# A change to a kernel

A Trainium2 kernel in raw Bass. Each change is traced through the code before it is run; then its result is given, and at the end why.

## The inputs

From the reference program:

~~~python
kernel_name = 'mk_adaln_d4_jaxref_r8_b0dc43'
~~~

The reference program's inputs, by name, type and shape:

~~~text
L0_attn_x: float32 [16, 256, 128]
L0_attn_w_qkv: float32 [128, 384]
L0_attn_w_out: float32 [128, 128]
L0_attn_bandha_gate: float32 [16, 8]
L0_ffn_gate_w: float32 [64, 128]
L0_ffn_gate_bias: float32 [64]
L0_ffn_w_gate: float32 [64, 128, 64]
L0_ffn_w_up: float32 [64, 128, 64]
L0_ffn_w_down: float32 [64, 64, 128]
L0_c: float32 [16, 128]
L0_wmod: float32 [128, 768]
L1_attn_Wq: float32 [128, 256]
L1_attn_Wk: float32 [128, 256]
L1_attn_Wv: float32 [128, 256]
L1_attn_Wo: float32 [256, 128]
L1_attn_lambda_q1: float32 [16, 8]
L1_attn_lambda_k1: float32 [16, 8]
L1_attn_lambda_q2: float32 [16, 8]
L1_attn_lambda_k2: float32 [16, 8]
L1_attn_rms_scale: float32 [16]
L1_ffn_Wfc_s: float32 [128, 512]
L1_ffn_bfc_s: float32 [512]
L1_ffn_Wproj_s: float32 [512, 128]
L1_ffn_bproj_s: float32 [128]
L1_ffn_Wr: float32 [128, 8]
L1_ffn_Wfc: float32 [8, 128, 512]
L1_ffn_bfc: float32 [8, 512]
L1_ffn_Wproj: float32 [8, 512, 128]
L1_ffn_bproj: float32 [8, 128]
L1_c: float32 [16, 128]
L1_wmod: float32 [128, 768]
L2_attn_Wq: float32 [128, 128]
L2_attn_bq: float32 [128]
L2_attn_Wk: float32 [8, 128]
L2_attn_Wv: float32 [8, 128]
L2_attn_bv: float32 [8]
L2_attn_Wo: float32 [128, 128]
L2_attn_bo: float32 [128]
L2_ffn_g1: float32 [128]
L2_ffn_g2: float32 [128]
L2_ffn_wq: float32 [128, 128]
L2_ffn_wk: float32 [128, 32]
L2_ffn_wv: float32 [128, 32]
L2_ffn_wo: float32 [128, 128]
L2_ffn_gate: float32 [128, 4]
L2_ffn_w1: float32 [4, 128, 384]
L2_ffn_w2: float32 [4, 384, 128]
L2_ffn_w3: float32 [4, 128, 384]
L2_c: float32 [16, 128]
L2_wmod: float32 [128, 768]
L3_attn_ln1_w: float32 [128]
L3_attn_ln1_b: float32 [128]
L3_attn_wq: float32 [128, 128]
L3_attn_bq: float32 [128]
L3_attn_wk: float32 [128, 128]
L3_attn_bk: float32 [128]
L3_attn_wv: float32 [128, 128]
L3_attn_bv: float32 [128]
L3_attn_wo: float32 [128, 128]
L3_attn_bo: float32 [128]
L3_attn_ln2_w: float32 [128]
L3_attn_ln2_b: float32 [128]
L3_attn_fc_w: float32 [128, 512]
L3_attn_fc_b: float32 [512]
L3_attn_proj_w: float32 [512, 128]
L3_attn_proj_b: float32 [128]
L3_ffn_w_router: float32 [8, 128]
L3_ffn_w1: float32 [8, 128, 176]
L3_ffn_w2: float32 [8, 176, 128]
L3_ffn_w3: float32 [8, 128, 176]
L3_c: float32 [16, 128]
L3_wmod: float32 [128, 768]
~~~

## The kernel

This version passes the check below. Parts that the changes do not touch are left out, as marked.

~~~python
from contextlib import ExitStack
import numpy as np
import concourse.bass as bass
from concourse import mybir
P = 128
F32 = mybir.dt.float32
BF16 = mybir.dt.bfloat16
ALU = mybir.AluOpType
ACT = mybir.ActivationFunctionType
AX = mybir.AxisListType.X
NB, T, D = 16, 256, 128
NTOK = NB * T
HD = 8
NEG = -1.0e30
PAIRS = [(0, 0), (0, 1), (1, 0), (0, 2), (2, 0), (1, 1)]
ROWS = HD * len(PAIRS)
MAX0 = ROWS
FREE = 65
C_ID, C_MEAN, C_TRI, C_COS, C_SIN = 0, 128, 256, 384, 640
# ... lines 20 to 63 left out
        self.bank = [ctx.enter_context(nc.psum_tensor(f"bank{i}", [P, 512], F32)) for i in range(8)]
        self.ID = self.CST[:, C_ID:C_ID + P]
        self.MEAN = self.CST[:, C_MEAN:C_MEAN + P]
    def sb(self, name, shape, dt=F32, ctx=None):
        return (ctx or self.ctx).enter_context(self.nc.sbuf_tensor(name, shape, dt))
# ... lines 69 to 72 left out
def start_phase(c, x_in):
# ... lines 74 to 76 left out
    with ExitStack() as ctx:
# ... lines 78 to 122 left out
        def _(v):
# ... lines 124 to 130 left out
            for n, j in enumerate((2, 5)):
# ... lines 132 to 135 left out
                v.tensor_scalar(SG[:, :, n, :], SG[:, :, n, :], -1.0, None, ALU.add).then_inc(sign_done, 1)
# ... lines 137 to 139 left out
            for j in (1, 4):
                v.tensor_scalar(c.MOD[:, :, j, :], c.MOD[:, :, j, :], 1.0, None, ALU.add).then_inc(mod_done, 1)
# ... lines 142 to 172 left out
        self.sem, self.base, self.per = sem, 0, 1
    def value(self, b, k=None):
        return b * self.per + (self.base + (self.per if k is None else k))
def after(eng, signal, b, k=None):
    value = signal.value(b, k)
    if not isinstance(value, int) or value > 0:
        eng.wait_ge(signal.sem, value)
# ... lines 180 to 190 left out
def attention_phase(c, cfg):
    nc, bank = c.nc, c.bank
    NH, HK, HV, VW = cfg["NH"], cfg["HK"], cfg["HV"], cfg["VW"]
    causal, rope, diff = cfg["causal"], cfg.get("rope"), cfg.get("diff")
    centered, eps = cfg["centered"], cfg["eps"]
    R = NH // 16
    KR = HD * min(HK, 16)
    QK = 2 if rope else R
    U = NH // 16
# ... lines 200 to 205 stand in the diff
    R2 = cfg["CW"] // P
    OW = VW + 1
    kof = lambda h: h * HK // NH
    vof = lambda h: h * HV // NH
    vslot = lambda h: vof(h) if PK == 1 else (h ^ 1 if HV == 16 else 2 * vof(h) + 1 - h % 2)
    head = lambda p: p if PK == 1 else p // 8 * 8 + 2 * (p % 4) + p // 4 % 2
    NC = 3 * P if causal else 4 * P
    SCALE = float(HD) ** -0.5
    l = cfg["layer"]
    SRC, DST = cfg["src"], cfg["dst"]
    with ExitStack() as ctx:
        sb = lambda name, shape, dt=F32: c.sb(cfg["name"] + name, shape, dt, ctx)
        QH = sb("QH", [KROWS, 3, NH, T], BF16)
# ... lines 219 to 232 stand in the diff
        RC = sb("RC", [P, 2, 4 * PK])
        CX = sb("CX", [P, 3, 2, cfg["CW"] // VW, VW])
        CTT = sb("CTT", [P, R2, T])
        TMP = sb("TMP", [P, T])
        WQ = sb("WQ", [P, (2 if rope else 1) * R * P])
        WK = sb("WK", [P, (2 if rope else 1) * (R * P if HK > 1 else HD)])
        WV = sb("WV", [P, SV * VW])
        WO = sb("WO", [P, R2, D])
        COL = sb("COL", [P, 4])
# ... lines 242 to 245 left out
        if diff:
# ... lines 247 to 249 left out
            CSQ = sb("CSQ", [P, 2, 16, VW])
# ... lines 251 to 254 left out
                      "ls_ready", "le_ready", "lam_ready"))
        rows_in, rows_ready = c.sem(cfg["name"][0:2] + "rows_in"), c.sem(cfg["name"][0:2] + "rows_ready")
# ... lines 257 to 272 stand in the diff
        for n, key in enumerate(("bq", "bo", "cscale", "gain")):
            loads.append((COL[:, n:n + 1], cfg.get(key) or "zero"))
# ... lines 275 to 278 left out
        if diff:
            loads += [(LQ[:, n, :, :].rearrange("p h d -> p (h d)"), f"lam{n}") for n in range(4)]
        NW = 16 * len(loads)
        if PK == 2:
            v_place = lambda j: VX[:, j, :, 1:3, 0:VW]
            v_source = bank[6][:, 0:2 * SV * VW].rearrange("p (m a d) -> p m a d", a=2, d=VW)
        else:
            v_place = lambda j: VX[:, j, :, 0, 0:VW]
            v_source = bank[6][:, 0:2 * SV * VW].rearrange("p (m d) -> p m d", d=VW)
        has = lambda stage, t: not isinstance(t, int) or 0 <= t + stage < NB
# ... lines 289 to 315 stand in the diff
        nc.disable_value_cache = True
        block = ctx.enter_context(nc.Block())
        @block.sync
        def _(sp):
            for dst, src in loads:
                sp.dma_start(dst, c.ins[src]).then_inc(w_in, 16)
# ... lines 322 to 328 stand in the diff
                    b, j = t + 2, (m + 2) % 3
                    for r in range(R):
                        after(sp, st_ready, b - 3)
                        for a, ready in enumerate((hi_ready, mid_ready, lo_ready)):
                            after(sp, ready, b, r + 1)
                            if r == a == 0:
                                for z in range(2):
                                    sp.dma_start(QH[MAX0 + z:MAX0 + z + 1, j, :, :], ZR[:, :]).then_inc(parts_sent[0].sem, 16)
                            for n, pair in enumerate(PAIRS):
                                rows = slice(HD * n, HD * n + HD)
                                if pair[0] == a:
                                    sp.dma_start(QH[rows, j, 16 * r:16 * r + 16, :], SPL[:, r, a, 0, :]).then_inc(parts_sent[r].sem, 16)
                                if pair[1] == a:
                                    sp.dma_start(KH[rows, j, 16 * r:16 * r + min(HK, 16), :], SPL[0:KR, r, a, 1, :]).then_inc(parts_sent[r].sem, 16)
            steps(sp, step)
        @block.gpsimd
        def _(pool):
# ... lines 346 to 348 left out
            pool.wait_ge(zeroed, 3)
            ones = VX[:, :, :, 1:3, VW:OW] if PK == 2 else VX[:, :, :, 1:2, 0:1]
# ... lines 351 to 364 stand in the diff
                        for r in range(R):
                            if h == L_SPLIT[r]:
                                after(pool, hi_ready, b, r + 1)
                                after(pool, lo_ready, b, r)
                                nc.gpsimd.tensor_tensor(RES[:, :, :], QKF[:, :, :], SPL[:, r, 0, :, :], ALU.subtract)\
                                    .then_inc(res_ready.sem, 1)
                                after(pool, mid_ready, b, r + 1)
                                nc.gpsimd.tensor_tensor(SPL[:, r, 2, :, :], RES[:, :, :], SPL[:, r, 1, :, :], ALU.subtract)\
# ... lines 373 to 379 left out
        def _(act):
# ... lines 381 to 383 left out
            if diff:
                act.wait_ge(ls_ready, 2)
                nc.scalar.activation(LE[:, :, :], LS[:, :, :], ACT.Exp).then_inc(le_ready, 1)
            def copy_set(b, s):
                after(act, pv_done, b, PK * (s + 1))
                after(act, t_ready, b, s - 1)
# ... lines 390 to 408 stand in the diff
                                act.wait_ge(vx_ones, 1)
                            after(act, pv_done, b - 3)
                            nc.scalar.copy(v_place((m + 2) % 3), v_source).then_inc(v_copied.sem, 1)
                        for r in range(R):
                            if h == L_SPLIT[r]:
# ... lines 414 to 431 stand in the diff
                            after(act, dif_ready, b)
                            nc.scalar.activation(CSQ[:, :, :, :], CX[:, (m - 1) % 3, :, :, :], ACT.Square).then_inc(csq_ready.sem, 1)
                        if h == L_CTT:
                            after(act, ctt_ready, b)
                            after(act, o_ready, b - 1)
                            nc.scalar.activation(CTT[:, :, :].rearrange("p r t -> p (r t)"), bank[7][:, 0:R2 * T], ACT.Identity,
                                                 scale=COL[:, 2:3] if diff else 1.0).then_inc(ctt_copied.sem, 1)
                    if has(0, t):
# ... lines 440 to 442 left out
                        nc.scalar.activation(PR[:, h % 8, :], bank[2 + h % 2][:, 0:NC], ACT.Exp, scale=SCALE)\
                            .then_inc(p_ready.sem, 1)
# ... lines 445 to 448 left out
        def _(pe):
# ... lines 450 to 453 left out
                pe.wait_ge(gate_ready, 1)
            def scores(b, j, h):
# ... lines 456 to 463 stand in the diff
                if causal:
                    pe.matmul(o[:, 0:P], q(0), k(0), start=True, stop=True)
                    pe.matmul(o[:, P:2 * P], q(1, FREE), k(0, FREE), start=True, stop=True)
                    mm = pe.matmul(o[:, 2 * P:3 * P], q(1), k(1), start=True, stop=True)
                else:
                    k = KH[0:FREE, j, kof(h), :]
                    pe.matmul(o[:, 0:T], q(0), k, start=True, stop=True)
                    mm = pe.matmul(o[:, T:2 * T], q(1), k, start=True, stop=True)
# ... lines 472 to 479 stand in the diff
                q = lambda n, rows=KROWS: QH[0:rows, j, h, n * P:(n + 1) * P]
                if causal:
                    pe.matmul(o[:, 0:P], k(0), q(0), start=True, stop=True)
                    pe.matmul(o[:, P:2 * P], k(0, FREE), q(1, FREE), start=True, stop=True)
                    mm = pe.matmul(o[:, 2 * P:3 * P], k(1), q(1), start=True, stop=True)
                else:
                    q = QH[0:FREE, j, h, :]
                    pe.matmul(o[:, 0:T], k(0), q, start=True, stop=True)
                    mm = pe.matmul(o[:, T:2 * T], k(1), q, start=True, stop=True)
                mm.then_inc(st_ready.sem, 1)
            def values(b, j, u):
# ... lines 491 to 494 left out
                for n in range(2):
                    for g in range(4):
# ... lines 497 to 502 left out
                        mm = pe.matmul(o, w, rhs, start=(a == 0 and n == 0), stop=(a == PK - 1 and n == 1), skip_group_check=True)
                mm.then_inc(pv_done.sem, 1)
            def turn(b, s):
                after(pe, ct_ready, b, s + 1)
                for n in range(2):
                    mm = pe.transpose(bank[7][:, n * P:(n + 1) * P], CTS[:, s % 2, n * P:(n + 1) * P], c.ID)
                mm.then_inc(t_ready.sem, 1)
# ... lines 510 to 516 stand in the diff
                        if h == L_VAR:
                            after(pe, v_copied, b - 1)
                            after(pe, sq_ready, b)
                            for n in range(2):
                                mm = pe.matmul(bank[6][:, T + n:T + n + 1], SQ[:, n * P:(n + 1) * P], c.MEAN[:, 0:1],
                                               start=True, stop=True)
                            mm.then_inc(var_ready.sem, 1)
                        if h == L_BC:
                            after(pe, dg_ready, b)
# ... lines 526 to 549 stand in the diff
                    if has(0, t):
                        scores_t(t, m, h)
                    if burst_at(h) and has(burst_at(h)[1], t):
                        u, back = burst_at(h)
                        values(t + back, (m + back) % 3, u)
# ... lines 555 to 569 stand in the diff
                        if h == L_CTT:
# ... lines 571 to 577 stand in the diff
                                for r in range(R2):
                                    src = CX[:, (m - 1) % 3, n, :, :].rearrange("p h d -> p (h d)")[:, r * P:(r + 1) * P]
                                    mm = pe.transpose(bank[7][:, r * T + n * P:r * T + (n + 1) * P], src, c.ID)
                            mm.then_inc(ctt_ready.sem, 1)
                        if h == L_OUT:
                            after(pe, ctt_copied, b)
# ... lines 584 to 602 stand in the diff
            def fill(j):
                if j == 0:
                    v.wait_ge(rows_in, 32)
                for rows in (slice(32, 64), slice(64, KROWS)):
                    for dst, src, n in ((QH, QC, NH), (KH, KC, HK)):
                        v.tensor_copy(dst[rows, j, :, :], src[rows, :].unsqueeze(1).to_broadcast([rows.stop - rows.start, n, T])).then_inc(rows_ready, 1)
            fill(0)
# ... lines 610 to 615 left out
            if diff:
                v.tensor_tensor(LQ[:, 0:4:2, :, :], LQ[:, 0:4:2, :, :], LQ[:, 1:4:2, :, :], ALU.mult).then_inc(ls_ready, 1)
                v.wait_ge(ls_ready, 1)
                v.tensor_reduce(LS[:, :, :], LQ[:, 0:4:2, :, :], AX, ALU.add).then_inc(ls_ready, 1)
                v.wait_ge(le_ready, 1)
                v.scalar_tensor_tensor(NLAM[:, :], LE[:, 1, :], -0.8, LE[:, 0, :], ALU.add, ALU.subtract).then_inc(lam_ready, 1)
                v.tensor_scalar(COL[:, 2:3], COL[:, 2:3], 1.0 - 0.8, None, ALU.mult).then_inc(lam_ready, 1)
                v.wait_ge(lam_ready, 2)
            def turned(b, j, s):
                after(v, t_ready, b, s + 1)
                o = bank[7][:, 0:T].rearrange("p (n g x) -> p n g x", n=2, g=4 * PK)
                after(v, cx_ready, b, s)
# ... lines 628 to 634 stand in the diff
                    return
                lam = NLAM[:, 2 * s:2 * s + 2].unsqueeze(1).to_broadcast([P, 2, 2])
                v.tensor_tensor(RC[:, :, 1:4:2], RC[:, :, 1:4:2], lam, ALU.mult).then_inc(dif_ready.sem, 1)
                after(v, dif_ready, b, 2 * s + 1)
                v.tensor_tensor(CX2[:, :, :, :], o[:, :, :, 0:VW], scale, ALU.mult).then_inc(cx_ready.sem, 1)
                after(v, cx_ready, b, s + 1)
# ... lines 641 to 647 stand in the diff
                                    negate=True).then_inc(s_used.sem, 1)
                else:
                    v.tensor_reduce(NMQ[:, :, h], bank[h % 2][:, 0:NC].rearrange("p (n k) -> p n k", n=2), AX, ALU.max,
                                    negate=True).then_inc(s_used.sem, 1)
            def step(t, m):
# ... lines 653 to 678 stand in the diff
                                if rope:
                                    if n == 0:
# ... lines 681 to 684 left out
                                    v.tensor_tensor(RES[:, 1, :], bank[6][:, T:2 * T], c.CST[:, C_SIN:C_SIN + T], ALU.mult)\
                                        .then_inc(qk_copied.sem, 1)
# ... lines 687 to 690 left out
                                elif cfg.get("bq"):
                                    v.tensor_scalar(QKF[:, 0, :], bank[6][:, 0:T], COL[:, 0:1], None, ALU.add)
                                else:
                                    v.tensor_copy(QKF[:, 0, :], bank[6][:, 0:T])
                                v.tensor_copy(QKF[0:KR, 1, :], bank[6][0:KR, T:2 * T]).then_inc(qk_copied.sem, 1)
                        if h == L_V + 1 and cfg.get("bv"):
                            after(v, v_ready, b)
                            if isinstance(t, int) and t == -2:
                                v.wait_ge(vx_ones, 1)
# ... lines 700 to 716 stand in the diff
                            after(v, csq_ready, b)
                            after(v, cr_ready, b - 1)
                            v.tensor_reduce(CM[:, :, :], CSQ[:, :, :, :], AX, ALU.add).then_inc(cm_ready.sem, 1)
                            after(v, cm_ready, b, 1)
                            v.tensor_scalar(CM[:, :, :], CM[:, :, :], 1.0 / VW, 1e-5, ALU.mult, ALU.add).then_inc(cm_ready.sem, 1)
                        if diff and h == L_CTT - 1:
# ... lines 723 to 726 left out
                        if h == L_TMP:
                            after(v, o_ready, b)
                            after(v, x_updated, b - 1)
                            if cfg.get("plain"):
                                v.tensor_copy(TMP[:, :], bank[7][:, 0:T]).then_inc(tmp_ready.sem, 1)
                            else:
                                v.tensor_scalar(TMP[:, :], bank[7][:, 0:T], COL[:, 1:2], c.MOD[:, l, 2, one(b)],
                                                ALU.add, ALU.mult).then_inc(tmp_ready.sem, 1)
                            after(v, tmp_ready, b)
                            v.tensor_tensor(DST[:, tok(b)], DST[:, tok(b)], TMP[:, :], ALU.add).then_inc(x_updated.sem, 1)
# ... lines 737 to 744 stand in the diff
    return slice(b * n, (b + 1) * n) if isinstance(b, int) else bass.ds(b * n, n)
def one(b):
    return slice(b, b + 1) if isinstance(b, int) else bass.ds(b, 1)
def norm_phase(c, cfg, NT, LG=None, prefetch=()):
    nc, bank, SRC, centered = c.nc, c.bank, cfg["nsrc"], cfg["ncentered"]
    E = cfg.get("E", 0) if LG is not None else 0
    with ExitStack() as ctx:
        sb = lambda name, shape, dt=F32: c.sb(cfg["name"] + "n" + name, shape, dt, ctx)
        XC, SQ, XN = sb("XC", [P, 4, T]), sb("SQ", [P, 2, T]), sb("XN", [P, T])
        H = sb("H", [P, 4, T])
        VE, RS, DG = sb("VE", [P, 2, 2]), sb("RS", [P, 2, 2]), sb("DG", [P, 2, 2, P])
        COL, WR = sb("COL", [P, 2]), sb("WR", [P, max(E, 1)])
        S = signals(c, n_mean=int(centered), n_xc=int(centered), n_sq=1, n_var=1, n_ve=1, n_rs=1, n_dg=1, n_bc=1, n_xn=1,
# ... lines 758 to 762 left out
        has = lambda stage, t: not isinstance(t, int) or 0 <= t + stage < NB
# ... lines 764 to 779 left out
        def _(pe):
            if loads:
                pe.wait_ge(w_in, 16 * len(loads))
            def step(t, m):
                if has(0, t) and centered:
                    after(pe, xc, t - 2)
                    pe.matmul(bank[m % 2][:, 0:T], c.MEAN, SRC[:, tok(t)], start=True, stop=True).then_inc(mean.sem, 1)
                if has(-3, t):
# ... lines 788 to 790 left out
                    for n in range(2):
                        mm = pe.matmul(bank[4 + d][:, n * P:(n + 1) * P], c.ONES[:, :], DG[:, d, n, :], start=True, stop=True)
                    mm.then_inc(bc.sem, 1)
                if has(-1, t):
# ... lines 795 to 797 left out
                    for n in range(2):
                        mm = pe.matmul(bank[2 + d][:, n:n + 1], SQ[:, d, n * P:(n + 1) * P], c.MEAN[:, 0:1], start=True, stop=True)
                    mm.then_inc(var.sem, 1)
                if E and has(-4, t):
# ... lines 802 to 804 left out
                    for n in range(2):
                        mm = pe.matmul(bank[6 + d][:, n * E:(n + 1) * E], H[:, m % 4, n * P:(n + 1) * P], WR[:, :],
                                       start=True, stop=True)
                    mm.then_inc(logits.sem, 1)
            steps(pe, step)
        @block.gpsimd
        def _(pool):
            def step(t, m):
                if has(-1, t):
# ... lines 814 to 816 left out
                    nc.gpsimd.tensor_tensor(RS[:, d, :], VE[:, d, :], c.HALF[:, 0:2], ALU.pow).then_inc(rs.sem, 1)
            steps(pool, step)
        @block.scalar
        def _(act):
            def step(t, m):
                if has(0, t):
# ... lines 823 to 825 left out
                    nc.scalar.activation(SQ[:, m % 2, :], XC[:, m, :] if centered else SRC[:, tok(t)], ACT.Square).then_inc(sq.sem, 1)
                if has(-4, t):
                    after(act, hr, t - 4)
                    nc.scalar.copy(NT[:, tok(t - 4)], H[:, m % 4, :]).then_inc(copied.sem, 1)
            steps(act, step)
        @block.vector
        def _(v):
            if loads:
                v.wait_ge(w_in, 16 * len(loads))
            def step(t, m):
# ... lines 836 to 856 left out
                if has(-3, t):
# ... lines 858 to 862 left out
                    if cfg.get("ngain"):
                        scale, shift = COL[:, 0:1], (COL[:, 1:2] if cfg.get("nshift") else 0.0)
                    else:
                        l, k = cfg["layer"], cfg["nmod"]
                        scale, shift = c.MOD[:, l, k + 1, one(b)], c.MOD[:, l, k, one(b)]
# ... lines 868 to 876 left out
def combine_phase(c, cfg, LG, CB3, CBF):
    nc, bank, E, name = c.nc, c.bank, cfg["E"], cfg["name"]
    N = NT_TILES
    G = 8
    with ExitStack() as ctx:
        sb = lambda nm, shape, dt=F32: c.sb(name + "c" + nm, shape, dt, ctx)
        PB, W = sb("PB", [P, N, E]), sb("W", [P, N, E])
# ... lines 884 to 887 left out
        EP = min(E, 32)
# ... lines 889 to 891 left out
        if E == 64:
            SFC, BIAS, M8 = sb("SFC", [P, N, E]), sb("BIAS", [P, E]), sb("M8", [P, N, 8])
            T1, SEL = sb("T1", [P, N, E]), sb("SEL", [P, N, E])
            M1, M2, CNT, GB = (sb(nm, [P, N, 8]) for nm in ("M1", "M2", "CNT", "GB"))
            RUN = sb("RUN", [P, N, E])
# ... lines 897 to 936 left out
        def _(pe):
            if E == 64:
                for n in range(N):
                    pe.wait_ge(r_run, b0["run"] + max(n, 1))
                    o = bank[n // 8][:, (n % 8) * E:(n % 8 + 1) * E]
                    mm = pe.matmul(o, c.CST[:, C_TRI:C_TRI + P], SEL[:, n, :], start=True, stop=(n == 0))
                    if n:
                        mm = pe.matmul(o, c.ONES[:, :], RUN[:, n, :], start=False, stop=True)
                    mm.then_inc(r_pos, 1)
            pe.wait_ge(r_val, b0["val"] + 1)
            for k in range(NK):
# ... lines 948 to 951 left out
                for n in range(4):
                    mm = pe.transpose(bank[4 + k % 4][0:EP, n * P:(n + 1) * P], W[:, 4 * g + n, pl * EP:(pl + 1) * EP], c.ID)
# ... lines 954 to 1046 left out
def experts_phase(c, cfg, NT, W1, W3, W2, CB3, CBF, w_in, nw):
    nc, bank, name = c.nc, c.bank, cfg["name"]
# ... lines 1049 to 1060 left out
    with ExitStack() as ctx:
        sb = lambda nm, shape, dt=F32: c.sb(name + "e" + nm, shape, dt, ctx)
        SG, HS, T1 = sb("SG", [P, 2, F]), sb("HS", [P, 4, F]), sb("T1", [P, F])
        SELB = sb("SELB", [P, max(NBC, 1), P], BF16)
        COL, FB, BPJ, TMP = sb("COL", [P, 1]), sb("FB", [P, NCH]), sb("BPJ", [8, P]), sb("TMP", [P, T])
# ... lines 1066 to 1071 left out
        S = signals(c, e_g=NCH, e_u=NCH * int(glu), e_act=NCH, e_bc=NBC, e_t1=NCH * int(glu), e_hs=NGT, e_dn=NCH,
                    e_y=int(CBF is not None), e_tmp=2 * int(bool(cfg.get("ybias") or cfg.get("plus"))), e_used=2)
        g_ready, u_ready, act_done, bc_ready, t1_ready, hs_ready, dn_done, y_ready, y_tmp, y_used = S
# ... lines 1075 to 1095 left out
        def _(pe):
# ... lines 1097 to 1117 left out
            def down(i, j, m):
# ... lines 1119 to 1124 left out
                mm = pe.matmul(bank[6 + j][:, :], W2[:, m, :], HS[:, m % 4, :], start=(m == 0), stop=(m == NCH - 1 and CBF is None))
# ... lines 1126 to 1194 left out
def linear_attention_phase(c, NT):
    nc, bank = c.nc, c.bank
    N = NT_TILES
    with ExitStack() as ctx:
        sb = lambda nm, shape, dt=F32: c.sb("l" + nm, shape, dt, ctx)
        WQKV, BIAS, WO, BO = sb("WQKV", [P, 384]), sb("BIAS", [1, 384]), sb("WO", [P, P]), sb("BO", [P, 1])
        X, V, RL, EX, FQK = sb("X", [P, 2, P]), sb("V", [P, 2, P]), sb("RL", [P, 256]), sb("EX", [P, 256]), sb("F", [P, 2, 256])
        M1, M2 = sb("M1", [P, 2, 8, 8, 16]), sb("M2", [P, 16, 8, 8])
# ... lines 1203 to 1205 left out
        S = signals(c, l_x=1, l_p=1, l_v=1, l_rl=1, l_ex=1, l_f=1, l_m1=1, l_kv=1, l_ks=1, l_m2=1, l_num=1,
                    l_dq=1, l_dn=2, l_rd=1, l_at=1, l_t=1, l_att=1, l_o=1, l_y=1)
        xr, pr, vr, rl, ex, fr, m1, kv, ks, m2, num, dq, dn, rd, at, tr, att, orr, yr = S
        has = lambda stage, t: not isinstance(t, int) or 0 <= t + stage < N
# ... lines 1210 to 1320 left out
def ffn(c, cfg):
    with ExitStack() as ctx:
        sb = lambda nm, shape, dt=F32: c.sb(cfg["name"] + nm, shape, dt, ctx)
        NCH, E = cfg["NCH"], cfg.get("E")
# ... lines 1325 to 1332 left out
        CBF = sb("CBF", [8, NTOK]) if cfg.get("ebias") else None
# ... lines 1334 to 1379 left out
    heads = lambda w, n: f(w.reshape(-1, n // 16, 16, HD).transpose(0, 1, 3, 2).reshape(w.shape[0], -1))
# ... lines 1381 to 1450 left out
~~~

## The check

Each version is built for the chip and then run in the instruction-level simulator with its race detector on. The run must end, and the outputs must be finite and agree with the reference within bounds. A version can fail by a data race, a semaphore race, a deadlock, NaN or inf, wrong values, a read of memory that it has not written, or a refusal by the build. The simulator fills memory that was never written with NaN and refuses most reads of bytes that still belong to an earlier tile. The race detector takes semaphore waits and drains, with what follows from them, as order. Queue order serves between TensorE's matmuls and transposes, except in the row-tile case below; on another engine it does not order a compute instruction's write after an earlier compute instruction's read, whatever the distance. It also counts as data races, when nothing orders them, two engines on one PSUM bank and 32-partition quadrant, reads included; two matmuls from different row tiles of one tiling mode into one bank and quadrant; and two Pool instructions in which different Q7 cores both read or both write the same 16 partitions, the cores being counted from each operand's start partition. A wait on an engine's compute instruction covers its earlier compute instructions. Most reads of SBUF or PSUM bytes last written under another tensor's name are refused, padding included.

## Change 1, to the kernel above

~~~diff
--- before.py
+++ after.py
@@ -200,6 +200,7 @@
     DF = int(bool(diff))
     PK = 2 if VW == 8 else 1
     NU = NH // 4
+    HG = NH // 2
     NS = NU // PK
     SV = HV if PK == 1 or HV == 16 else 2 * HV
     KROWS = P if causal else FREE
@@ -219,14 +220,15 @@
         KH = sb("KH", [KROWS, 3, HK, T], BF16)
         VX = sb("VX", [P, 3, 2 * SV // PK, 2 * PK, 16])
         PR = sb("PR", [P, 8, NC])
-        XC, SQ, XN, H = (sb(n, [P, T]) for n in ("XC", "SQ", "XN", "H"))
+        XC, SQ, XN = (sb(n, [P, T]) for n in ("XC", "SQ", "XN"))
+        H = sb("H", [P, 3, T])
         VE, RS, DG = sb("VE", [P, 2]), sb("RS", [P, 2]), sb("DG", [P, 2, P])
         QKF = sb("QKF", [P, 2, T])
         RES = sb("RES", [P, 2, T])
         SPL = sb("SPL", [P, R, 3, 2, T], BF16)
         NM3 = sb("NM3", [P, NH, 3])
         NMQ = sb("NMQ", [P, 2, NH])
-        M2 = sb("M2", [NH, 2, T], BF16)
+        M2 = sb("M2", [HG, 2, 2, T], BF16)
         ZR = sb("ZR", [NH, T], BF16)
         QC, KC = sb("QC", [P, T], BF16), sb("KC", [P, T], BF16)
         CTS = sb("CTS", [P, 2, T])
@@ -257,16 +259,16 @@
         S = signals(c, mean_ready=int(centered), xc_ready=int(centered), sq_ready=1, var_ready=1, ve_ready=1, rs_ready=1, dg_ready=1, bc_ready=1,
                     xn_ready=1, h_ready=1, qk_ready=QK, qk_copied=QK, half_ready=int(bool(rope)), rope_ready=int(bool(rope)),
                     hi_ready=R, res_ready=R, mid_ready=R, lo_ready=R, parts_sent=16 * 14, parts_sent_1=16 * 12 * (R - 1),
-                    v_ready=1, v_copied=1, s_ready=NH, s_used=NH, nmq_ready=2 * int(causal), mt_ready=1, mhi_ready=1, mlo_ready=1, m_sent=16 * 2,
+                    v_ready=1, v_copied=1, s_ready=NH, s_used=NH, nmq_ready=4 * int(causal), mt_ready=2, mhi_ready=2, mlo_ready=2, m_sent_0=16 * 2, m_sent_1=16 * 2,
                     st_ready=NH, p_ready=NH, pv_done=NU, ct_ready=NS, t_ready=NS, rc_ready=NS, cx_ready=NS,
                     dif_ready=2 * NS * DF, csq_ready=DF, cm_ready=2 * DF, cr_ready=DF, cxn_ready=DF,
                     ctt_ready=1, ctt_copied=1, o_ready=1, tmp_ready=1, x_updated=1)
         (mean_ready, xc_ready, sq_ready, var_ready, ve_ready, rs_ready, dg_ready, bc_ready, xn_ready, h_ready, qk_ready,
          qk_copied, half_ready, rope_ready, hi_ready, res_ready, mid_ready, lo_ready, parts_sent_0, parts_sent_1,
-         v_ready, v_copied, s_ready, s_used, nmq_ready, mt_ready, mhi_ready, mlo_ready, m_sent, st_ready, p_ready, pv_done, ct_ready, t_ready, rc_ready,
+         v_ready, v_copied, s_ready, s_used, nmq_ready, mt_ready, mhi_ready, mlo_ready, m_sent_0, m_sent_1, st_ready, p_ready, pv_done, ct_ready, t_ready, rc_ready,
          cx_ready, dif_ready, csq_ready, cm_ready, cr_ready, cxn_ready, ctt_ready, ctt_copied,
          o_ready, tmp_ready, x_updated) = S
-        parts_sent = (parts_sent_0, parts_sent_1)[:R]
+        parts_sent, m_sent = (parts_sent_0, parts_sent_1)[:R], (m_sent_0, m_sent_1)
         f_ready = rope_ready if rope else qk_copied
         loads = [(WQ[:, :], cfg["wq"]), (WK[:, :], cfg["wk"]), (WV[:, :], cfg["wv"]),
                  (WO[:, :, :].rearrange("p r d -> p (r d)"), cfg["wo"])]
@@ -289,27 +291,34 @@
         tok = lambda b: slice(b * T, (b + 1) * T) if isinstance(b, int) else bass.ds(b * T, T)
         one = lambda b: slice(b, b + 1) if isinstance(b, int) else bass.ds(b, 1)
         def steps(eng, step):
-            for t in range(-2, 2):
+            for t in range(-3, 1):
                 step(t, t % 3)
             with eng.Fori(0, 4) as i:
-                for k in range(2, 5):
+                for k in range(1, 4):
                     step(i * 3 + k, k % 3)
-            for t in range(14, 17):
+            for t in range(13, 17):
                 step(t, t % 3)
-        L_MEAN, L_VAR, L_POW, L_DG, L_BC, L_XN, L_QK, L_V = 0, 2, 2, 3 * U, 4 * U, 5 * U, 6 * U, 10 * U + 2
-        L_SPLIT = [10] if rope else [L_QK + 2 + 2 * r * U for r in range(R)]
+        L_QK = [2 * n * U for n in range(QK)]
+        L_V = 2 * QK * U if not rope else 4
+        L_SPLIT = [5] if rope else [L_QK[r] + 2 for r in range(R)]
+        L_MEAN = L_V + 2
+        L_SQ = L_MEAN + 2 if centered else L_MEAN
+        L_VAR = L_SQ + U
+        L_VE = L_VAR + 1
+        L_DG = L_VE + U
+        L_BC = L_DG + 1
+        L_XN = L_BC + 1
+        L_H = L_XN + 1
         L_SCORES = 2
         N_SCORES = cfg["score_slots"]
         heads_at = lambda h: range(*(min(max(k - L_SCORES, 0), N_SCORES) * NH // N_SCORES for k in (h, h + 1)))
-        L_NMQ = L_SCORES + N_SCORES
-        L_MT = L_NMQ
-        L_MSPLIT = L_MT + 1
-        L_MSEND = L_MSPLIT + 1
+        L_NMQ = [13, 24] if diff else [7, L_SCORES + N_SCORES]
         burst_at = lambda h: ((h - 5) // 4 % NU, 0 if h >= 5 else -1) if h % 4 == 1 else None
         copy_at = {(4 * PK * (s + 1) + 2) % NH: (s, (4 * PK * (s + 1) + 2) // NH) for s in range(NS)}
-        turn_at = {4 * PK * (s + 1) + 4: s for s in range(NS)}
+        turn_at = {4 * PK * (s + 1) + 3: s for s in range(NS)}
         late = lambda h, at: [(s, p // NH) for p, s in at.items() if p % NH == h]
-        L_LAST = 4 * PK * NS + 4 - NH
+        turns_before = lambda h: sum(p < h for p in turn_at)
+        L_LAST = 4 * PK * NS + 3 - NH
         L_COMBINE = L_LAST + 2
         L_CTT = L_COMBINE + 4 if diff else L_LAST + 2
         L_OUT, L_TMP = L_CTT + 1, L_CTT + (1 if diff else 2)
@@ -322,7 +331,7 @@
             for dst, src in ((QC, "qrows"), (KC, "krows")):
                 sp.dma_start(dst[32:P, :].bitcast(F32), c.ins[src if causal or dst is KC else "norows"]).then_inc(rows_in, 16)
             def step(t, m):
-                if isinstance(t, int) and t <= 0:
+                if isinstance(t, int) and -2 <= t <= 0:
                     sp.wait_ge(zeroed, 2)
                     sp.wait_ge(rows_ready, 4 * (t + 2) + 2)
                 if has(2, t):
@@ -351,14 +360,16 @@
             nc.gpsimd.memset(ones, 1.0).then_inc(vx_ones, 1)
             def step(t, m):
                 for h in range(NH):
-                    if has(2, t):
-                        b = t + 2
-                        if h == L_POW:
+                    if has(3, t):
+                        b = t + 3
+                        if h == L_VE:
                             after(pool, ve_ready, b)
                             after(pool, dg_ready, b - 1)
                             nc.gpsimd.tensor_tensor(RS[:, :], VE[:, :], c.HALF[:, 0:2], ALU.pow).then_inc(rs_ready.sem, 1)
+                    if has(2, t):
+                        b = t + 2
                         for n in range(2 if rope else 0):
-                            if h == L_QK + 1 + 2 * n:
+                            if h == L_QK[n] + 1:
                                 after(pool, qk_copied, b, n + 1)
                                 nc.gpsimd.tensor_tensor(QKF[:, n, :], RES[:, 0, :], RES[:, 1, :], ALU.add)\
                                     .then_inc((half_ready, rope_ready)[n].sem, 1)
@@ -390,19 +401,21 @@
                 nc.scalar.copy(CTS[:, s % 2, :], bank[4 + s % 2][:, 0:T]).then_inc(ct_ready.sem, 1)
             def step(t, m):
                 for h in range(NH):
-                    if has(2, t):
-                        b = t + 2
-                        if h == L_MEAN:
+                    if has(3, t):
+                        b = t + 3
+                        if h == L_SQ:
                             if centered:
                                 after(act, xc_ready, b)
                             after(act, var_ready, b - 1)
                             nc.scalar.activation(SQ[:, :], XC[:, :] if centered else SRC[:, tok(b)], ACT.Square)\
                                 .then_inc(sq_ready.sem, 1)
-                        if h == L_XN:
+                        if h == L_H:
                             after(act, xn_ready, b)
-                            after(act, v_ready, b - 1)
+                            after(act, v_ready, b - 3)
                             scale, shift = (c.MOD[:, l, 1, one(b)], c.MOD[:, l, 0, one(b)]) if centered else (COL[:, 3:4], 0.0)
-                            nc.scalar.activation(H[:, :], XN[:, :], ACT.Identity, bias=shift, scale=scale).then_inc(h_ready.sem, 1)
+                            nc.scalar.activation(H[:, m, :], XN[:, :], ACT.Identity, bias=shift, scale=scale).then_inc(h_ready.sem, 1)
+                    if has(2, t):
+                        b = t + 2
                         if h == L_V + 1 and not cfg.get("bv"):
                             after(act, v_ready, b)
                             if isinstance(t, int) and t == -2:
@@ -414,18 +427,20 @@
                                 after(act, f_ready, b, None if rope else r + 1)
                                 after(act, parts_sent[r], b - 1)
                                 nc.scalar.copy(SPL[:, r, 0, :, :], QKF[:, :, :]).then_inc(hi_ready.sem, 1)
-                            if h == L_SPLIT[r] + 1:
+                            if h == L_SPLIT[r] + 2:
                                 after(act, res_ready, b, r + 1)
                                 nc.scalar.copy(SPL[:, r, 1, :, :], RES[:, :, :]).then_inc(mid_ready.sem, 1)
-                    if has(1, t) and h == L_MSPLIT:
+                    for g in range(2 if has(1, t) else 0):
                         b = t + 1
-                        after(act, mt_ready, b)
-                        after(act, m_sent, b - 1)
-                        nc.scalar.copy(M2[:, 0, :], bank[7][0:NH, 0:T]).then_inc(mhi_ready.sem, 1)
-                    if has(1, t) and h == L_MSEND:
-                        after(act, mlo_ready, t + 1)
-                        for a in range(2):
-                            act.dma_start(QH[MAX0 + a:MAX0 + a + 1, (m + 1) % 3, :, :], M2[:, a, :]).then_inc(m_sent.sem, 16)
+                        if h == L_NMQ[g] + 1:
+                            after(act, mt_ready, b, g + 1)
+                            after(act, m_sent[g], b - 1)
+                            nc.scalar.copy(M2[:, g, 0, :], bank[7][0:HG, 0:T]).then_inc(mhi_ready.sem, 1)
+                        if h == L_NMQ[g] + 2:
+                            after(act, mlo_ready, b, g + 1)
+                            for a in range(2):
+                                act.dma_start(QH[MAX0 + a:MAX0 + a + 1, (m + 1) % 3, g * HG:(g + 1) * HG, :], M2[:, g, a, :])\
+                                    .then_inc(m_sent[g].sem, 16)
                     if has(-1, t):
                         b = t - 1
                         if diff and h == L_COMBINE:
@@ -456,8 +471,8 @@
                 after(pe, s_used, b, h - 1)
                 if h % 16 == 0:
                     after(pe, parts_sent[h // 16], b)
-                if h == 0 and isinstance(b, int) and b < 3:
-                    pe.wait_ge(rows_ready, 4 * b + 4)
+                if h == 0 and isinstance(b, int) and b < 2:
+                    pe.wait_ge(rows_ready, 4 + 8 * b)
                 o = bank[h % 2]
                 q = lambda n, rows=KROWS: QH[0:rows, j, h, n * P:(n + 1) * P]
                 k = lambda n, rows=KROWS: KH[0:rows, j, kof(h), n * P:(n + 1) * P]
@@ -472,8 +487,8 @@
                 mm.then_inc(s_ready.sem, 1)
             def scores_t(b, j, p):
                 after(pe, p_ready, b, p - 1)
-                if p == 0:
-                    after(pe, m_sent, b)
+                if p % HG == 0:
+                    after(pe, m_sent[p // HG], b)
                 h = head(p)
                 o = bank[2 + p % 2]
                 k = lambda n, rows=KROWS: KH[0:rows, j, kof(h), n * P:(n + 1) * P]
@@ -510,7 +525,27 @@
             def step(t, m):
                 for h in range(NH):
                     if has(2, t):
-                        b = t + 2
+                        b, j = t + 2, (m + 2) % 3
+                        for n in range(QK):
+                            if h == L_QK[n]:
+                                after(pe, h_ready, b)
+                                after(pe, qk_copied, b, n)
+                                if rope:
+                                    w = (WQ, WK)[n]
+                                    pe.matmul(bank[6][:, 0:T], w[:, 0:P], H[:, j, :], start=True, stop=True)
+                                    mm = pe.matmul(bank[6][:, T:2 * T], w[:, P:2 * P], H[:, j, :], start=True, stop=True)
+                                else:
+                                    pe.matmul(bank[6][:, 0:T], WQ[:, n * P:(n + 1) * P], H[:, j, :], start=True, stop=True)
+                                    mm = pe.matmul(bank[6][0:KR, T:2 * T], WK[:, n * P:n * P + KR], H[:, j, :], start=True, stop=True)
+                                mm.then_inc(qk_ready.sem, 1)
+                        if h == L_V:
+                            after(pe, qk_copied, b)
+                            for n in range(2):
+                                mm = pe.matmul(bank[6][:, n * SV * VW:(n + 1) * SV * VW], H[:, j, n * P:(n + 1) * P], WV[:, :],
+                                               start=True, stop=True)
+                            mm.then_inc(v_ready.sem, 1)
+                    if has(3, t):
+                        b = t + 3
                         if h == L_MEAN and centered:
                             after(pe, v_copied, b - 1)
                             pe.matmul(bank[6][:, 0:T], c.MEAN, SRC[:, tok(b)], start=True, stop=True).then_inc(mean_ready.sem, 1)
@@ -526,24 +561,6 @@
                             for n in range(2):
                                 mm = pe.matmul(bank[6][:, T + n * P:T + (n + 1) * P], c.ONES[:, :], DG[:, n, :], start=True, stop=True)
                             mm.then_inc(bc_ready.sem, 1)
-                        for n in range(QK):
-                            if h == L_QK + 2 * n * U:
-                                after(pe, h_ready, b)
-                                after(pe, qk_copied, b, n)
-                                if rope:
-                                    w = (WQ, WK)[n]
-                                    pe.matmul(bank[6][:, 0:T], w[:, 0:P], H[:, :], start=True, stop=True)
-                                    mm = pe.matmul(bank[6][:, T:2 * T], w[:, P:2 * P], H[:, :], start=True, stop=True)
-                                else:
-                                    pe.matmul(bank[6][:, 0:T], WQ[:, n * P:(n + 1) * P], H[:, :], start=True, stop=True)
-                                    mm = pe.matmul(bank[6][0:KR, T:2 * T], WK[:, n * P:n * P + KR], H[:, :], start=True, stop=True)
-                                mm.then_inc(qk_ready.sem, 1)
-                        if h == L_V:
-                            after(pe, qk_copied, b)
-                            for n in range(2):
-                                mm = pe.matmul(bank[6][:, n * SV * VW:(n + 1) * SV * VW], H[:, n * P:(n + 1) * P], WV[:, :],
-                                               start=True, stop=True)
-                            mm.then_inc(v_ready.sem, 1)
                     if has(1, t):
                         for n in heads_at(h):
                             scores(t + 1, (m + 1) % 3, n)
@@ -555,15 +572,12 @@
                     for s, back in late(h, turn_at):
                         if has(-back, t):
                             b = t - back
-                            if s == 0 and not diff:
+                            after(pe, cx_ready, b, s)
+                            if turns_before(L_OUT) == s and not back:
                                 after(pe, tmp_ready, b - 1)
-                            else:
-                                after(pe, cx_ready, b, s)
-                            if s == (1 if diff else 0):
-                                after(pe, tmp_ready, b - 1)
-                            if 4 * PK * (s + 1) + 4 - 4 * PK < L_MT < 4 * PK * (s + 1) + 4 and has(1 - back, t):
-                                after(pe, mhi_ready, b + 1)
-                                after(pe, mlo_ready, b + 1)
+                            for g in range(2):
+                                if turns_before(L_NMQ[g]) == s and not back and has(1, t):
+                                    after(pe, mlo_ready, t + 1, g + 1)
                             turn(b, s)
                     if has(-1, t):
                         b = t - 1
@@ -571,7 +585,7 @@
                             if diff:
                                 after(pe, cxn_ready, b)
                                 if has(0, t):
-                                    after(pe, cx_ready, t, 1)
+                                    after(pe, cx_ready, t, turns_before(L_CTT))
                             else:
                                 after(pe, cx_ready, b)
                             for n in range(2):
@@ -584,19 +598,22 @@
                             for r in range(R2):
                                 mm = pe.matmul(bank[7][:, 0:T], WO[:, r, :], CTT[:, r, :], start=(r == 0), stop=(r == R2 - 1))
                             mm.then_inc(o_ready.sem, 1)
-                    if has(1, t) and h == L_MT:
+                    for g in range(2 if has(1, t) else 0):
                         b = t + 1
-                        if causal:
-                            after(pe, nmq_ready, b)
-                        else:
-                            after(pe, s_used, b)
-                        if diff and has(0, t):
-                            after(pe, cx_ready, t, (L_MT - 8) // 4 + 1)
-                        if has(-1, t):
-                            after(pe, tmp_ready, t - 1)
-                        for n in range(2):
-                            mm = pe.transpose(bank[7][0:NH, n * P:(n + 1) * P], NMQ[:, n, :], c.ID)
-                        mm.then_inc(mt_ready.sem, 1)
+                        if h == L_NMQ[g]:
+                            if causal:
+                                after(pe, nmq_ready, b, 2 * g + 2)
+                            else:
+                                after(pe, s_used, b, HG * (g + 1))
+                            if has(0, t):
+                                after(pe, cx_ready, t, turns_before(L_NMQ[g]))
+                            if has(-1, t):
+                                after(pe, tmp_ready, t - 1)
+                            if g:
+                                after(pe, mlo_ready, b, g)
+                            for n in range(2):
+                                mm = pe.transpose(bank[7][0:HG, n * P:(n + 1) * P], NMQ[:, n, g * HG:(g + 1) * HG], c.ID)
+                            mm.then_inc(mt_ready.sem, 1)
             steps(pe, step)
         @block.vector
         def _(v):
@@ -628,7 +645,7 @@
                 v.reciprocal(RC[:, :, :], o[:, :, :, VW:OW].rearrange("p n g x -> p n (g x)")).then_inc(rc_ready.sem, 1)
                 after(v, rc_ready, b, s + 1)
                 if s == 0:
-                    after(v, ctt_ready, b - 3)
+                    after(v, ctt_ready, b - 2)
                 scale = RC[:, :, :].unsqueeze(3).to_broadcast([P, 2, 4 * PK, VW])
                 if not diff:
                     v.tensor_tensor(CX[:, j, :, 8 * s:8 * s + 8, :], o[:, :, :, 0:VW], scale, ALU.mult).then_inc(cx_ready.sem, 1)
@@ -641,7 +658,7 @@
                 v.tensor_tensor(CX[:, j, :, 2 * s:2 * s + 2, :], CX2[:, :, 0:4:2, :], CX2[:, :, 1:4:2, :], ALU.add).then_inc(dif_ready.sem, 1)
             def maxima(b, h):
                 after(v, s_ready, b, h + 1)
-                if h == 0:
+                if h == 0 and not causal:
                     after(v, mt_ready, b - 1)
                 if causal:
                     v.tensor_reduce(NM3[:, h, :], bank[h % 2][:, 0:NC].rearrange("p (n k) -> p n k", n=3), AX, ALU.max,
@@ -653,26 +670,8 @@
                 for h in range(NH):
                     if has(2, t):
                         b = t + 2
-                        if h == L_MEAN and centered:
-                            after(v, mean_ready, b)
-                            after(v, xn_ready, b - 1)
-                            v.tensor_tensor(XC[:, :], SRC[:, tok(b)], bank[6][:, 0:T], ALU.subtract).then_inc(xc_ready.sem, 1)
-                        if h == L_VAR:
-                            after(v, var_ready, b)
-                            after(v, rs_ready, b - 1)
-                            v.tensor_scalar(VE[:, :], bank[6][:, T:T + 2], eps, None, ALU.add).then_inc(ve_ready.sem, 1)
-                        if h == L_DG:
-                            after(v, rs_ready, b)
-                            after(v, bc_ready, b - 1)
-                            v.tensor_scalar(DG[:, 0, :], c.ID, RS[:, 0:1], None, ALU.mult)
-                            v.tensor_scalar(DG[:, 1, :], c.ID, RS[:, 1:2], None, ALU.mult).then_inc(dg_ready.sem, 1)
-                        if h == L_XN:
-                            after(v, bc_ready, b)
-                            after(v, h_ready, b - 1)
-                            v.tensor_tensor(XN[:, :], XC[:, :] if centered else SRC[:, tok(b)], bank[6][:, T:2 * T],
-                                            ALU.mult).then_inc(xn_ready.sem, 1)
                         for n in range(QK):
-                            if h == L_QK + 2 * n * U + 1:
+                            if h == L_QK[n] + 1:
                                 if isinstance(t, int) and t == -2 and n == 0:
                                     v.wait_ge(zeroed, 2)
                                 after(v, qk_ready, b, n + 1)
@@ -700,17 +699,40 @@
                             after(v, pv_done, b - 3)
                             bv = BV[:, :].rearrange("p (h d) -> p h d", h=SV).unsqueeze(1).to_broadcast([P, 2, SV, VW])
                             v.tensor_tensor(v_place((m + 2) % 3), v_source, bv, ALU.add).then_inc(v_copied.sem, 1)
+                    if has(3, t):
+                        b = t + 3
+                        if h == L_MEAN + 1 and centered:
+                            after(v, mean_ready, b)
+                            after(v, xn_ready, b - 1)
+                            v.tensor_tensor(XC[:, :], SRC[:, tok(b)], bank[6][:, 0:T], ALU.subtract).then_inc(xc_ready.sem, 1)
+                        if h == L_VE:
+                            after(v, var_ready, b)
+                            after(v, rs_ready, b - 1)
+                            v.tensor_scalar(VE[:, :], bank[6][:, T:T + 2], eps, None, ALU.add).then_inc(ve_ready.sem, 1)
+                        if h == L_DG:
+                            after(v, rs_ready, b)
+                            after(v, bc_ready, b - 1)
+                            v.tensor_scalar(DG[:, 0, :], c.ID, RS[:, 0:1], None, ALU.mult)
+                            v.tensor_scalar(DG[:, 1, :], c.ID, RS[:, 1:2], None, ALU.mult).then_inc(dg_ready.sem, 1)
+                        if h == L_XN:
+                            after(v, bc_ready, b)
+                            after(v, h_ready, b - 1)
+                            v.tensor_tensor(XN[:, :], XC[:, :] if centered else SRC[:, tok(b)], bank[6][:, T:2 * T],
+                                            ALU.mult).then_inc(xn_ready.sem, 1)
                     if has(1, t):
                         b = t + 1
                         for n in heads_at(h):
                             maxima(b, n)
-                        if h == L_NMQ and causal:
-                            after(v, s_used, b)
-                            v.tensor_copy(NMQ[:, 0, :], NM3[:, :, 0]).then_inc(nmq_ready.sem, 1)
-                            v.tensor_tensor(NMQ[:, 1, :], NM3[:, :, 1], NM3[:, :, 2], ALU.min).then_inc(nmq_ready.sem, 1)
-                        if h == L_MSPLIT:
-                            after(v, mhi_ready, b)
-                            v.tensor_tensor(M2[:, 1, :], bank[7][0:NH, 0:T], M2[:, 0, :], ALU.subtract).then_inc(mlo_ready.sem, 1)
+                        for g in range(2):
+                            heads = slice(g * HG, (g + 1) * HG)
+                            if h == L_NMQ[g] and causal:
+                                after(v, s_used, b, HG * (g + 1))
+                                after(v, mt_ready, b - 1, g + 1)
+                                v.tensor_copy(NMQ[:, 0, heads], NM3[:, heads, 0]).then_inc(nmq_ready.sem, 1)
+                                v.tensor_tensor(NMQ[:, 1, heads], NM3[:, heads, 1], NM3[:, heads, 2], ALU.min).then_inc(nmq_ready.sem, 1)
+                            if h == L_NMQ[g] + 1:
+                                after(v, mhi_ready, b, g + 1)
+                                v.tensor_tensor(M2[:, g, 1, :], bank[7][0:HG, 0:T], M2[:, g, 0, :], ALU.subtract).then_inc(mlo_ready.sem, 1)
                     if has(-1, t):
                         b = t - 1
                         if diff and h == L_COMBINE:
@@ -737,8 +759,8 @@
                     for s, back in late(h - 1, turn_at):
                         if has(-back, t):
                             turned(t - back, (m - back) % 3, s)
-                if isinstance(t, int) and t < 0:
-                    fill(t + 3)
+                if isinstance(t, int) and t < -1:
+                    fill(t + 4)
             steps(v, step)
     close(c, S)
 def tok(b, n=T):
~~~

### Trace

1. Hunks in order.
- Constants: `HG = NH // 2`.
- Buffers: `H` gets three slots; `M2` becomes `[HG, 2, 2, T]`.
- Signals: `nmq_ready` 4 per batch; `mt_ready`, `mhi_ready`, `mlo_ready` 2; `m_sent` splits in two.
- Schedule: prologue t=-3..0, loop k=1..3, epilogue 13..16; norm work moves to stage 3; `L_*` slots are redone; `turn_at` becomes `4 * PK * (s + 1) + 3`; `turns_before` is new.
- SP: the `rows_ready` guard narrows to -2..0.
- Pool, Act: norm work moves to stage 3; the mid copy goes to `L_SPLIT[r] + 2`; the maxima split runs per group g.
- PE: QK and V read `H[:, j, :]`; bank 6 order is QK, V, then the next batch's norm; turn, CTT and transpose waits on bank 7 change.
- DVE: norm moves; NMQ copies run per group; the `mt_ready` wait in `maxima` is noncausal only; `ctt_ready` goes from b-3 to b-2; `fill(t + 4)`.

2. Loop cover. The prologue runs -3,-2,-1,0; Fori with i=0..3 and k=1..3 gives 1..12; the epilogue gives 13..16. Stage 3 covers b=0 at t=-3 to b=15 at t=12; stage -1 covers b=0 at t=1 to b=15 at t=16. `m` is t mod 3, so `H[:, m, :]` at b=t+3 is slot b mod 3, and the reader's `(m + 2) % 3` at b=t+2 is also b mod 3. Slot reuse is held by `after(act, v_ready, b - 3)`, and V follows QK on PE. At t=1, a value for b-2 with b=t is 0, not negative.

3. `fill`: `fill(0)` gives `rows_ready` 4, the end of t=-3 gives 8, the end of t=-2 gives 12. SP waits for 2, 6 and 10, which is the first pair of each fill, rows 32:64. PE waits for 4 at b=0 and 12 at b=1, and 12 also covers b=2. All are reachable.

4. Bank 6. Does stage 3 norm collide with V? MEAN waits `after(pe, v_copied, b - 1)`, and so does VAR when not centered. The following QK waits `h_ready` of its batch, which follows the DVE read of BC through `xn_ready`. Ordered.

5. `NM3` in the causal case loses the `mt_ready` wait at h=0. Could a new maximum overwrite NM3 while the prior NMQ copy reads it? DVE waited `mhi_ready` for both groups of b-1 before its mlo instructions; Act reached that after `mt_ready`, and PE after `nmq_ready, b, 2 * g + 2`. The read is complete by that chain.

6. M group DMAs. Group g writes QH rows 48 and 49 for heads g*HG up to, not including, (g+1)*HG only. PE has waited `s_used` or `nmq_ready` for those heads, so the first-pass reads are over. `head(p)` permutes inside blocks of 8, so p below HG needs only group 0. `M2` reuse is held by `after(act, m_sent[g], b - 1)`.

7. Bank 7, NH=16 and PK=2 (NS=2). `turn_at` is {11: 0, 19: 1}, so the turns run at h=11 and at h=3 of the next step. The turn at h=3 has no direct mlo wait for group 1, because `not back` is false. It waits `ct_ready`, though, and Act issued that copy after its own `after(act, mlo_ready, b, g + 1)` at `L_NMQ[g] + 2`, provided that slot is inside the step. `score_slots` is left out, so its number cannot be checked. DVE's `turned` runs at h=12 and h=4.

8. Bank 7, the diff case. The code fixes PK=1 here: `RC[:, :, 1:4:2]` multiplies a `[P, 2, 2]` broadcast, so 4*PK is 4. `L_NMQ = [13, 24]` needs more than 16 slots, so NH=32, NU=8 and NS=8. `turn_at` keys are 7, 11, 15, 19, 23, 27, 31 and 35. The last maps to h=3 with back=1.
PE waits: turn 1 at h=11 waits tmp (`turns_before(10)` is 1); transpose g=0 at h=13 waits cx count 2; turn 2 at 15 waits mlo 1; transpose g=1 at 24 waits cx count 5; turn 5 at 27 waits mlo 2. These pair up.

9. Does DVE have a matching `turned` for every turn? DVE runs `for s, back in late(h - 1, turn_at)` under `for h in range(NH)`. `late` keeps p with `p % NH == h`, here h-1. For h=0..31 the argument is -1..30.
- p=7..27 are met at h=8..28.
- p=35 gives 3, met at h=4.
- p=31 gives 31, which would need h=32, and no such trip exists. At h=0 the argument is -1, and `p % NH` is never -1.
So `turned` for s=6 is never issued. The old keys 8..36 had residues 8..28, 0 and 4, all reachable.

10. Follow batch 0. At t=0, h=31, PE waits `after(pe, cx_ready, b, s)` with value 6, given by s=0..5, and turns s=6, so `t_ready` is 7. DVE skips it. At t=1, h=3, PE comes to s=7 and waits `cx_ready` for 0*8+7=7, but the semaphore stands at 6. DVE's only later `cx_ready` increment is in `turned(b, j, 7)` at h=4, which first waits `t_ready` for 8. PE would raise that only after the turn it is holding. Act only copies CTS and raises no `cx_ready`. Each engine waits on the other for ever.
The circle does not depend on timing. For PK=1 the residue NH-1 always occurs, at s = NH/4 - 2; for PK=2 it never does.

11. Remaining places. Transposes into `bank[7][0:HG, ...]` and the DVE subtraction start at partition 0 with one PSUM input, which is legal. For NH=32 the split slots are [2, 6] with mid copies at 4 and 8, V is at 8, and the norm runs from h=10 on; Pool's wait for mid is met by Act before Act needs Pool. The configurations' `score_slots` for diff is unseen, but step 10 does not need it.

12. Weighing. The norm shift, the H slots, the row fills and the group DMAs hold on the printed lines. The turn moved to residue 3 while DVE still looks one slot back without wrapping from 31. The diff layer should stop at its second turn across a step boundary, on every schedule. No race was found that comes earlier. The forecast is a deadlock.

Verdict before the run: it deadlocks (chance of passing: 4 in 100).

### Result

The version deadlocked.

~~~text
DeadlockException: Deadlock detected!
simulate(): machine quiescent with 7 timeline(s) still parked — deadlock:
  Core 0: PE waits for DVE, DVE waits for PE.
  The program has branches, so an instruction said to be still to come may never run.
  Core 0: PE is stuck at I-69495 (FusedRegOps, just before kernel.py:523): cx_ready (Sem166) is 38 and must be >= 39. DVE I-28532 (TensorTensor, kernel.py:656) would add 1, but comes 7 instructions after I-28501, where DVE is stuck; 70 more instructions would add to it.
  Core 0: DVE is stuck at I-28501 (TensorReduce, kernel.py:664): s_ready (Sem152) is 323 and must be >= 324. PE I-23081 (Matmult, kernel.py:482) adds 1 on each pass of its loop, and PE is stuck in that loop at I-69495; 383 more instructions would add to it.
  Core 0: PL is stuck at I-19446 (TensorTensor, kernel.py:387): cm_ready (Sem169) is 0 and must be >= 2. DVE I-28589 (TensorReduce, kernel.py:741) would add 1, but comes 20 instructions after I-28501, where DVE is stuck; 13 more instructions would add to it.
  Core 0: SP is stuck at I-19094 (DMACopy, kernel.py:349): hi_ready (Sem144) is 23 and must be >= 24. ACT I-19901 (TensorCopy, kernel.py:429) adds 1 on each pass of its loop, and ACT is stuck in that loop at I-69255; 27 more instructions would add to it.
  Core 0: ACT is stuck at I-69255 (FusedRegOps, just before kernel.py:458): st_ready (Sem160) is 292 and must be >= 293. PE I-23026 (Matmult, kernel.py:499) adds 1 on each pass of its loop, and PE is stuck in that loop at I-69495; 415 more instructions would add to it.
~~~

## Trying a fix

Steps 9 and 10 found it. PE's wait for 39 on `cx_ready`, standing at 38, is their 7 against 6, likely above 32 from an earlier layer. The repair must issue `turned` for s=6, one slot after key 31, with `back` counted for that slot.

~~~diff
--- before.py
+++ after.py
@@ -757,5 +757,5 @@
                             after(v, tmp_ready, b)
                             v.tensor_tensor(DST[:, tok(b)], DST[:, tok(b)], TMP[:, :], ALU.add).then_inc(x_updated.sem, 1)
-                    for s, back in late(h - 1, turn_at):
+                    for s, back in late(h, {p + 1: s for p, s in turn_at.items()}):
                         if has(-back, t):
                             turned(t - back, (m - back) % 3, s)
~~~

Key 31 becomes 32, so DVE reads turn 6 at h=0 of the next step with back=1, before PE's turn 7 at h=3 asks for it. Batch and `CX` slot follow from back; batch 15 is served at t=16. Keys 12 and 20 keep the slots of the PK=2 layers. The remaining risk is a race or wait in the diff layer's later steps, or in later layers, that the deadlock hid. The bank 7 waits pair up on the printed lines, so a pass is likely. Chance of passing: 88 in 100.

The patched version passed the check.

The run confirms that `turned` for s=6 was the missing work, and that no later fault was hidden behind it; the patched version was not run on a chip. The patch cures the fault: the lost call is issued, with its batch and `CX` slot taken from `back`. The other keys keep their slots, so no part of the change is given up. The base of 32 rests on left-out lines, so it stays an inference; the difference of one does not depend on it.

## Why change 1 failed

A slot table split over two engines serves every turn only if each residue has a trip on both. `late(h - 1, turn_at)` inside `for h in range(NH)` tests -1 to NH-2. The old keys, ending in +4, had residues 8 to 28, 0 and 4 in this layer, which protected the passing kernel.

The code decides this: the increment is never issued at that point, so a chip would hang too (not run).

The trace in hindsight. The forecast was right, by the real cause. Step 9 decided it, and it holds.

Step 10 is false in its numbers: "waits `cx_ready` for 0*8+7=7, but the semaphore stands at 6". The message has 39 and 38, because `value` adds `self.base`. The difference of one stands. It also calls the increment in `turned(b, j, 7)` DVE's "only later" one. It is the only one left for batch 0; the calls for later batches would add to `cx_ready` too, but they come behind it on DVE. Step 10 also looked ahead to DVE's wait on `t_ready`. That wait is in the code, but DVE parked earlier, on `s_ready` in `maxima`, which runs before `turned` in a slot.

Step 12 miscounts the place: "its second turn across a step boundary". Only key 35 has back=1 on PE, so the turn that PE holds, s=7 of batch 0, is the first one across a step boundary. Step 8 also gives a reason that does not prove PK=1: `RC[:, :, 1:4:2]` has two columns for either PK. Its conclusion stands: `CSQ` has 16 heads and `turned` fills two per s, which needs NS=8, and `parts_sent` has at most two members, so R is at most 2, NH at most 32 and NU at most 8, which leaves PK=1.

Step 11 says that Pool's wait for mid is met "by Act before Act needs Pool". The order is the other way: Act's mid copy first waits for `res_ready` from Pool, and this is safe because Pool raises `res_ready` before it waits for `mid_ready`.

Steps 7 and 11 left `score_slots` open. The patched version passed with its value, so no race came from there.

To carry over. When a slot table is shifted and one engine looks up an unwrapped `h - 1` among keys taken modulo the loop length, list every residue for each configuration and check that each one that occurs, above all NH-1, still has a trip that consumes it.
